# A change to a kernel

A Trainium2 kernel in raw Bass. Each change is traced through the code before it is run; then its result is given, and at the end why.

## The inputs

From the reference program:

~~~python
kernel_name = 'mk_recurrent_d1_jaxref_r8_94d95e'
~~~

The reference program's inputs, by name, type and shape:

~~~text
L0_attn_x: float32 [4, 512, 256]
L0_attn_Wq: float32 [256, 2048]
L0_attn_Wk: float32 [256, 512]
L0_attn_Wv: float32 [256, 512]
L0_attn_Wo: float32 [2048, 256]
L0_ffn_gate_w: float32 [16, 256]
L0_ffn_w_gate_up: float32 [16, 256, 352]
L0_ffn_w_down: float32 [16, 176, 256]
L0_ffn_shared_gate_up: float32 [256, 704]
L0_ffn_shared_down: float32 [352, 256]
~~~

## The kernel

This version passes the check below. Parts that the changes do not touch are left out, as marked.

~~~python
from contextlib import ExitStack
import concourse.bass as bass
from concourse import mybir
F32 = mybir.dt.float32
F16 = mybir.dt.float16
BF16 = mybir.dt.bfloat16
U32 = mybir.dt.uint32
ACT = mybir.ActivationFunctionType
ALU = mybir.AluOpType
AX = mybir.AxisListType
P = 128
B, S, D = 4, 512, 256
KC = D // P
TOK = B * S
NT = TOK // P
QT = S // P
NH, NKV, DH = 16, 4, 128
GH = NH // NKV
NG = B * NKV
E_ROUTED, INTER, TOP_K = 16, 176, 2
E_SHARED = 2
HC = INTER // 2
GU = 2 * INTER
WG, WD = KC * GU, 2 * D
WE = WG + WD
SHARED_ROWS = [min(P, E_SHARED * INTER - c * P) for c in range(-(-E_SHARED * INTER // P))]
SHARED_WG = E_SHARED * WG
SHARED_W = SHARED_WG + len(SHARED_ROWS) * D
assert SHARED_W <= E_SHARED * WE and len(SHARED_ROWS) <= 4 and SHARED_ROWS[:-1] == [P] * (len(SHARED_ROWS) - 1)
# ... lines 30 to 33 left out
PAIR = 2
PAIRS = NT // PAIR
CHUNKS = len(SHARED_ROWS)
PAIRS_FIRST = 5
SH_FIRST = PAIRS_FIRST * CHUNKS
SH_TILES = PAIRS_FIRST * PAIR
SHARED_I = E_SHARED * INTER
ROUTED_END = SH_FIRST + R_TILES
# ... lines 42 to 54 left out
LAG = 2
# ... lines 56 to 132 left out
class Step:
# ... lines 134 to 138 left out
        self.after = like - STEPS
    def projects(self, back):
        return 0 <= self.like - back < STEPS
    def done(self, back=0):
        return self.n - back + 1
    def routed(self, back=0):
        return SH_FIRST <= self.like - back < ROUTED_END
    def tile(self, back=0):
        return self.n - (back + SH_FIRST)
    def shared(self, back=0):
        m = self.like - back
        return m if m < SH_FIRST else m - R_TILES
    def pair(self, back=0):
        return self.shared(back) // CHUNKS
    def chunk(self, back=0):
        return self.shared(back) % CHUNKS
    def parity(self, back):
        return (self.tile(back) + PAIRS_FIRST) % 2 if self.routed(back) else self.pair(back) % 2
    def ring(self, of, back=0):
        return (self.like - back - SH_FIRST) % of
# ... lines 159 to 163 left out
def build(nc, x, wq, wk, wv, wo, gate_t, w_gate_up, w_down, shared_gu, shared_down, rope, ident, mask, iota, tri, rows, digits, out):
    with ExitStack() as ctx:
# ... lines 166 to 169 left out
        ident_f = sb("ident_f", [P, P], F32)
# ... lines 171 to 215 left out
        count = compare[:, E_ROUTED * E_ROUTED:E_ROUTED * (E_ROUTED + NT)].rearrange("p (e t) -> p e t", t=NT)
        mask_f, tri_f = compare[:, 0:HALF], compare[:, P:2 * P]
        slot_u = sb("slot_u", [P, NT * TOP_K], U32)
        slot_to = sb("slot_to", [P, NT, TOP_K], F32)
        tiles = sb("tiles", [P, E_ROUTED], F32)
        tiles_to = sb("tiles_to", [P, E_ROUTED], F32)
        offset = sb("offset", [P, E_ROUTED], F32)
        slot = logit
        passed = sb("passed", [P, E_ROUTED], BF16)
        tile_e = sb("tile_e", [P, 1], F32)
        tile_b = sb("tile_b", [P, 1], BF16)
        group_u = sb("group_u", [1, E_GROUPS], U32)
        meta = sb("meta", [P, R_TILES, TAGS], F32)
        second = compare[:, 0:R_TILES]
        tile_w = compare[:, R_TILES:2 * R_TILES]
        padding = compare[:, 2 * R_TILES:3 * R_TILES]
        row_u = sb("row_u", [P, R_TILES], U32)
        NSTG, SCOLS = 6, 1024
        stage = sb("stage", [P, NSTG * SCOLS], F32)
        ERING = 5
        shared_s = [sb("shared_hi", [P, SHARED_W], F16), sb("shared_lo", [P, SHARED_W], BF16)]
        ARENA = 102400
        arena = sb("arena", [P, ARENA // 4], F32)
        taken = [0]
        def carve(cols, dt):
            size = 4 if dt == F32 else 2
            a = taken[0]
            taken[0] = a + cols * size // 4
            assert taken[0] * 4 <= ARENA
            return arena[:, a:taken[0]] if dt == F32 else arena[:, a:taken[0]].bitcast(dt)
        def split(cols):
            return [carve(cols, F16), carve(cols, BF16)]
        wkv_s, wq_s = split(2 * KC * 512), split(KC * 2048)
        rot_from = taken[0]
        rot_a = [carve(S, F32) for _ in range(3)]
        rot_b = [carve(S, F32) for _ in range(3)]
        early_free = taken[0]
        qT, kT, v_s = split(GH * S), split(S), split(S)
        wo_s = split(NH * D)
        probs = [carve(PCOLS, F32) for _ in range(2)]
        pT = [split(PCOLS) for _ in range(2)]
        oT = split(2 * GH * S)
        taken[0] = 0
        expert_at = carve(E_ROUTED * WE, F32)
        expert_s = [expert_at.bitcast(F16), expert_at.bitcast(BF16)]
        xT_from = taken[0]
        xT = [split(KC * P) for _ in range(4)]
# ... lines 263 to 269 stand in the diff
        ROT_FROM = rot_from // WE
        assert EARLY_GROUPS == 5
        HI_STEPS = [5 * n // 4 for n in range(E_ROUTED - AHEAD)]
        assert HI_STEPS[-1] < SH_FIRST
        nmax = sb("nmax", [P, 2, QT], F32)
        waited = sb("waited", [P, 2, len(SCORE_UNITS)], F32)
        rsum = sb("rsum", [P, 2, QT], F32)
        rinv = sb("rinv", [P, 2, QT], F32)
        x_back = stage[:, 0:NT * D].rearrange("p (t d) -> p t d", d=D)
        back = expert_at[:, 0:NT * TOP_K * D].rearrange("p (t k d) -> p t k d", t=NT, k=TOP_K)
        xs_dram = nc.dram_tensor("xs_dram", (R_TILES * P, DX), F32).ap()
        ys_dram = nc.dram_tensor("ys_dram", ((TOP_K * NT + R_TILES) * P, D), F32).ap()
        bank = [ctx.enter_context(nc.psum_tensor(f"bank{n}", [P, 512], F32)) for n in range(8)]
        score_bank, pt_bank, o_bank, misc_bank = bank[0:3], bank[3:5], bank[5], bank[6:8]
        gu_bank, hT_bank, y_bank = bank[0:2], bank[2:4], bank[4:6]
        xnT_bank = [bank[6:8], bank[3:5]]
        idle_bank = o_bank
        late_bank = [y_bank[(PAIRS_FIRST + R_TILES) % 2], y_bank[(PAIRS_FIRST + R_TILES + 1) % 2], bank[6]]
        gate_bank = [bank[7], bank[7], bank[7], gu_bank[(STEPS + 1 - SH_FIRST) % 2], bank[7]] + late_bank
        gate_before = {1: 0, 2: 1, 4: 2}
        gate_bank.append(gu_bank[(STEPS - SH_FIRST) % 2])
        def gate_cols(part):
            return gate_bank[part][:, 0:(PARTS[part].stop - PARTS[part].start) * D]
        x_in, x_second, ident_in, const_in, tab_in, gate_in = [sem("x_in0"), sem("x_in1"), sem("x_in2")], sem("x_second"), sem("ident_in"), sem("const_in"), sem("tab_in"), sem("gate_in")
        stage_in = [sem(f"stage_in{n}") for n in range(NSTG)]
        const_cast, zeroed, filled, fill_out, mask_zero = sem("const_cast"), sem("zeroed"), sem("filled"), sem("fill_out"), sem("mask_zero")
        w_hi, w_lo, w_lo_vector = sem("w_hi"), sem("w_lo"), sem("w_lo_vector")
        var_ready, rooted, centred, squared = sem("var_ready"), sem("rooted"), sem("centred"), sem("squared")
        gate_lo, scaled, xn_first, xn_ready, xnT_ps, xnT_hi, xnT_lo = sem("gate_lo"), sem("scaled"), sem("xn_first"), sem("xn_ready"), sem("xnT_ps"), sem("xnT_hi"), sem("xnT_lo")
        rt, topped, rt_shift, rt_exp, rt_sum = sem("rt"), sem("topped"), sem("rt_shift"), sem("rt_exp"), sem("rt_sum")
        indexed, picked, differ, selected, chosen, weighed, tagged = (
            sem("indexed"), sem("picked"), sem("differ"), sem("selected"), sem("chosen"), sem("weighed"), sem("tagged"))
        scanned, ranked, held_ready, over_ready, tiles_known, offset_ready, slotted, to_sum = (
            sem("scanned"), sem("ranked"), sem("held_ready"), sem("over_ready"), sem("tiles_known"), sem("offset_ready"), sem("slotted"), sem("to_sum"))
        copied, placed, slots_out, slot_tagged = sem("copied"), sem("placed"), sem("slots_out"), sem("slot_tagged")
        aggregated, newton, rows_hi, rows_lo, rows_zero, xnT_in = sem("aggregated"), sem("newton"), sem("rows_hi"), sem("rows_lo"), sem("rows_zero"), [sem(f"xnT_in{b}") for b in range(1, B)]
        passed_known, meta_read = sem("passed_known"), sem("meta_read")
        slots_ready, tile_known = sem("slots_ready"), sem("tile_known")
        rows_ready, rows_split, scattered, rows_known = sem("rows_ready"), sem("rows_split"), sem("scattered"), sem("rows_known")
        meta_in = sem("meta_in")
        scores, maxed, exped, inverted, normed = sem("scores"), sem("maxed"), sem("exped"), sem("inverted"), sem("normed")
        normed_last = sem("normed_last")
        pt_ps, pt_hi, pt_lo = sem("pt_ps"), sem("pt_hi"), sem("pt_lo")
        pv, o_hi, o_lo = sem("pv"), sem("o_hi"), sem("o_lo")
        misc_ps, misc_free = sem("misc_ps"), sem("misc_free")
        rot_add, rot_hi, rot_lo, v_hi = sem("rot_add"), sem("rot_hi"), sem("rot_lo"), sem("v_hi")
        shared_in, shared_hi, shared_w = sem("shared_in"), sem("shared_hi"), sem("shared_w")
# ... lines 317 to 321 left out
        gu_ps, silued, hidden, hT_ps, hT_hi, hT_lo, down_ps, y_done = (
            sem("gu_ps"), sem("silued"), sem("hidden"), sem("hT_ps"), sem("hT_hi"), sem("hT_lo"), sem("down_ps"), sem("y_done"))
# ... lines 324 to 330 left out
        W_URGENT, W_VECTOR = 2, 3
# ... lines 332 to 338 left out
        def w_part(ap, half):
            if not half:
                return ap
            side = "ab".index(half)
            return ap.rearrange("p (c n) -> p c n", c=KC)[:, :, side * GH * DH // 2:(side + 1) * GH * DH // 2]
        def low_parts(part):
            return WEIGHTS_ORDER.index(part) + 1
        X_TILES = (slice(0, QT // 2), slice(QT, 2 * QT), slice(2 * QT, NT))
        LATER = [slice(b * QT, (b + 1) * QT) for b in range(1, B)]
        ROOT_D = D ** 0.5
        X_SECOND = slice(QT // 2, QT)
        x_rows = x.rearrange("b (t p) d -> p (b t) d", p=P)
        SCATTERED = 16 * TOP_K * NT
        fill = compare[:, 2 * P:2 * P + DX]
        fill_rows = fill.rearrange("p (o d) -> p o d", o=1).to_broadcast([P, FILL_TILES, DX])
        def token_tiles(b):
            return slice(b * QT, (b + 1) * QT)
        def by_half(ap):
            return ap.rearrange("p (t i) -> p t i", i=HALF)
        def rotated(n, name):
            if name == "k":
                return by_half(kT[n])
            pair, h = int(name[1]) // 2, int(name[1]) % 2
            return qT[n][:, pair * 2 * S:(pair + 1) * 2 * S].rearrange("p (t h i) -> p t h i", h=2, i=HALF)[:, :, h]
        def row_halves(t):
            return row_t[:, t, 0:D // 2].bitcast(F16), row_t[:, t, D // 2:D].bitcast(BF16)
        def o_cols(rd, j):
            return bass.ds(((rd.i + (j < 0)) % 2) * (GH * S) + j % GH // 2 * 2 * S, 2 * S)
        def outputs(n, rd, j):
            return oT[n][:, o_cols(rd, j)].rearrange("p (h t s i) -> p t s h i", h=2, s=2, i=HALF)[:, :, j % 2]
        o_rows = o_bank[:].rearrange("p (t h i) -> p t h i", h=2, i=HALF)
        SHARED_AT = (ERING - E_SHARED) * WE
        def shared_parts(half):
            middle, full = SHARED_W // 2, SHARED_W - D
            parts = ((P, 0, middle),) if half == 0 else ((P, middle, full), (SHARED_ROWS[-1], full, SHARED_W))
            return [(slice(0, rows_), slice(a, b), slice(SHARED_AT + a, SHARED_AT + b)) for rows_, a, b in parts]
        def expert_parts(e):
            st, at = e % ERING * WE, 2 * e * WE
            for rows_, a, b in ((slice(0, P), 0, WG), (slice(0, HC), WG, WE)):
                yield stage[rows_, st + a:st + b], expert_s[0][rows_, at + a:at + b], expert_s[1][rows_, at + WE + a:at + WE + b]
        TE = [P, NT, E_ROUTED]
        EM = [P, E_ROUTED, E_ROUTED]
        over = compare[:, 0:E_ROUTED * E_ROUTED].rearrange("p (e m) -> p e m", m=E_ROUTED)
        def over_t(ap):
            return ap.rearrange("p (o e) -> p o e", o=1).to_broadcast(TE)
        def ffn_cols(part):
            return slice(PARTS[part].start * D, PARTS[part].stop * D)
# ... lines 386 to 394 stand in the diff
            return [w[0:rows_, at:at + PAIR * P] for w in hT_flat]
        def vector_hi(m):
            return False
        def silu_parts(st):
            if st.routed():
                return gu_bank[st.ring(2)][:, 0:INTER], gu_bank[st.ring(2)][:, INTER:GU], sg[:, st.ring(2), 0:INTER]
            rows_, n = SHARED_ROWS[st.chunk()], PAIR * P
            gu = gu_bank[st.ring(2)]
            return gu[0:rows_, 0:n], gu[0:rows_, n:2 * n], sg[0:rows_, st.ring(2), :]
        block = ctx.enter_context(nc.Block())
        @block.sync
        def _(sp):
            x_t, x_at = x.rearrange("b (t p) d -> p (b t) d", p=P), xn_t
            def load_weights(n):
                name = W_CHUNKS[n]
                if name[0] == "o":
                    host = wo[int(name[1]) * GH * DH:(int(name[1]) + 1) * GH * DH, :].rearrange("(h p) n -> p h n", p=P)
                else:
                    host = {"k": wk, "v": wv, "q": wq}[name[0]].rearrange("(c p) n -> p c n", p=P)
                    if name[0] == "q":
                        host = host[:, :, int(name[1]) * GH * DH:(int(name[1]) + 1) * GH * DH]
                if n == NSTG + W_VECTOR:
                    sp.wait_ge(w_lo_vector, 1)
                    sp.wait_ge(w_lo, low_parts("3b"))
                elif n >= NSTG:
                    sp.wait_ge(w_lo, low_parts(str(n - NSTG)))
                sp.dma_start(w_stage(n).rearrange("p (c n) -> p c n", n=host.shape[2]), host).then_inc(stage_in[n % NSTG], 16)
            def load_x(g):
                sp.dma_start(x_at[:, X_TILES[g]], x_t[:, X_TILES[g]]).then_inc(x_in[g], 16)
            load_x(0)
            sp.dma_start(ident_f[:], ident).then_inc(ident_in, 16)
            load_weights(0)
            load_weights(1)
            sp.dma_start(tab[:], rope.rearrange("a p s -> p a s")).then_inc(tab_in, 16)
            load_x(1)
            load_weights(2)
            load_weights(3)
            for dst, host in ((mask_f, mask), (tri_f, tri), (iota_f[:], iota), (row_id[:], rows), (digit[:], digits)):
                sp.dma_start(dst, host).then_inc(const_in, 16)
            load_x(2)
            for n in range(W_FIRST, N_CHUNKS - 2):
                load_weights(n)
            sp.wait_ge(filled, 1)
            xs_tiles = xs_dram.rearrange("(t p) d -> p t d", p=P)
            for c in range(FILLS):
                n = min(FILL_TILES, R_TILES - c * FILL_TILES)
                sp.dma_start(xs_tiles[:, c * FILL_TILES:c * FILL_TILES + n], fill_rows[:, 0:n]).then_inc(fill_out, 16)
# ... lines 442 to 452 left out
            full, at = len(SHARED_ROWS) - 1, SHARED_AT + SHARED_WG
            sp.dma_start(stage[:, at:at + full * D].rearrange("p (c n) -> p c n", c=full),
                         shared_down[0:full * P, :].rearrange("(c p) n -> p c n", p=P)).then_inc(shared_in, 16)
            sp.dma_start(stage[0:SHARED_ROWS[-1], at + full * D:at + (full + 1) * D], shared_down[full * P:, :]).then_inc(shared_in, 16)
            for e in range(E_ROUTED):
# ... lines 458 to 464 left out
                sp.dma_start(stage[0:HC, at + WG:at + WE].rearrange("p (c n) -> p c n", c=2),
                             w_down[e].rearrange("(c p) n -> p c n", p=HC)).then_inc(expert_in[e % ERING], 16)
# ... lines 467 to 484 left out
            for g in range(GROUPS):
                t = slice(g * BACK, (g + 1) * BACK)
                sp.dma_start(back[:, t], ys_t[:, t]).then_inc(back_in[g], 16)
# ... lines 488 to 496 left out
        def _(pool):
# ... lines 498 to 502 left out
            def weights_lo(part):
                n, half = int(part[0]), part[1:]
                hi, lo = w_split(n)
                pool.wait_ge(w_hi, n + 1)
                pool.tensor_tensor(w_part(lo, half), w_part(w_stage(n), half), w_part(hi, half), ALU.subtract).then_inc(w_lo, 1)
# ... lines 508 to 517 left out
            def rotate_lo(name, count, bufs=ROT_BUF):
                buf = bufs[name]
                pool.wait_ge(rot_hi, count)
                pool.tensor_tensor(rotated(1, name), by_half(rot_a[buf]), rotated(0, name), ALU.subtract).then_inc(rot_lo, 1)
# ... lines 522 to 528 left out
            def split_lo(b):
                hi, lo = row_halves(token_tiles(b))
                pool.wait_ge(rows_hi, b + 1)
                pool.tensor_tensor(lo, xn_t[:, token_tiles(b), :], hi, ALU.subtract).then_inc(rows_lo, 1)
# ... lines 533 to 553 left out
            def shared_lo(half):
                pool.wait_ge(shared_hi, half + 1)
                for rows_, to, at in shared_parts(half):
                    ins = pool.tensor_tensor(shared_s[1][rows_, to], stage[rows_, at], shared_s[0][rows_, to], ALU.subtract)
                ins.then_inc(shared_w, 1)
            def expert_lo(e):
                pool.wait_ge(expert_hi, e + 1)
                for src, hi, lo in expert_parts(e):
                    ins = pool.tensor_tensor(lo, src, hi, ALU.subtract)
                ins.then_inc(expert_low, 1)
            def refine_roots(part):
                at, done = LATER[part], 5 * part
# ... lines 566 to 568 left out
                pool.wait_ge(newton, done + 1)
                pool.tensor_tensor(r, r, v, ALU.mult).then_inc(newton, 1)
                pool.wait_ge(newton, done + 2)
                pool.tensor_scalar(r, r, -0.5, 1.5, ALU.mult, ALU.add).then_inc(newton, 1)
                pool.wait_ge(newton, done + 3)
                pool.tensor_tensor(inv, inv, r, ALU.mult).then_inc(newton, 1)
                pool.wait_ge(newton, done + 4)
                pool.tensor_tensor(shift[:, at], mv[:, at, 0], inv, ALU.mult).then_inc(newton, 1)
                pool.wait_ge(newton, done + 5)
# ... lines 578 to 587 left out
            def read_tags():
                pool.wait_ge(meta_in, 16)
                pool.tensor_scalar(padding, meta[:, :, 3], 0.0, None, ALU.is_lt)
                pool.tensor_tensor(tile_w, meta[:, :, 1], meta[:, :, 0], ALU.subtract)
                pool.tensor_tensor(second, meta[:, :, 3], own_slot, ALU.subtract).then_inc(meta_read, 1)
# ... lines 593 to 601 left out
            def shift_logits():
                pool.wait_ge(topped, QT)
                pool.tensor_tensor(prob[:], logit[:], top[:, :, 0:1].to_broadcast(TE), ALU.subtract).then_inc(rt_shift, 1)
            def choose():
# ... lines 606 to 608 left out
                for n in range(TOP_K):
                    ins = pool.tensor_tensor(pick[n], over_t(iota_f[:, 0:E_ROUTED]), topf[:, :, n:n + 1].to_broadcast(TE), ALU.subtract)
# ... lines 611 to 619 left out
            def rank_sums():
                pool.wait_ge(scanned, 1)
                pool.tensor_tensor(count, total[:], count, ALU.subtract).then_inc(offset_ready, 1)
                pool.wait_ge(offset_ready, 1)
                pool.tensor_tensor(slot[:], slot[:], count.rearrange("p e t -> p t e"), ALU.add).then_inc(offset_ready, 1)
            def tag():
# ... lines 626 to 633 left out
                pool.tensor_tensor(held[:], ends[:, 1:E_ROUTED + 1], ends[:, 0:E_ROUTED], ALU.subtract).then_inc(held_ready, 1)
                pool.wait_ge(held_ready, 1)
                pool.tensor_tensor(over, held[:].rearrange("p (e o) -> p e o", o=1).to_broadcast(EM),
                                   steps128[:].rearrange("p (o m) -> p o m", o=1).to_broadcast(EM), ALU.subtract).then_inc(over_ready, 1)
            def slots():
                pool.wait_ge(tiles_known, 1)
                pool.tensor_tensor(offset[:], tiles_to[:], tiles[:], ALU.subtract).then_inc(offset_ready, 1)
# ... lines 641 to 643 left out
                pool.tensor_tensor(offset[:], offset[:], ends[:, 0:E_ROUTED], ALU.subtract).then_inc(offset_ready, 1)
# ... lines 645 to 728 left out
            def add_pair(g):
                t = ffn_rows(g)
                pool.wait_ge(back_in[g], 16)
                pool.tensor_tensor(back[:, t, 0, :], back[:, t, 0, :], back[:, t, 1, :], ALU.add).then_inc(pair_sum, 1)
# ... lines 733 to 743 left out
        def _(act):
# ... lines 745 to 747 left out
            act.copy(gate_s[0][:], gate_f[:].rearrange("p c e -> p (c e)")).then_inc(const_cast, 1)
            def weights_hi(n):
                act.wait_ge(stage_in[n % NSTG], 16 * (n // NSTG + 1))
                act.copy(w_split(n)[0], w_stage(n)).then_inc(w_hi, 1)
# ... lines 752 to 756 left out
            def split_hi(b):
# ... lines 758 to 761 left out
                act.copy(row_halves(token_tiles(b))[0], xn_t[:, token_tiles(b), :]).then_inc(rows_hi, 1)
            def xnT_hi_part(side, c):
                at, n = c * TOK + side * S // 2, S // 2
                act.wait_ge(xnT_ps, side * KC + c + 1)
                act.copy(xnT[0][:, at:at + n], xnT_bank[side][c][:, 0:n]).then_inc(xnT_hi, 1)
# ... lines 767 to 777 left out
            def rotate_hi(name, count, bufs=ROT_BUF):
                act.wait_ge(rot_add, count)
                act.copy(rotated(0, name), by_half(rot_a[bufs[name]])).then_inc(rot_hi, 1)
            def value_hi(rd):
                act.wait_ge(misc_ps, rd.item("v"))
                act.copy(v_s[0], misc_bank[rd.bank("v")][:]).then_inc(v_hi, 1)
# ... lines 784 to 797 left out
            def probs_hi(h, j, units):
                for u in units:
                    at, cols = PT_UNIT_COLS[u]
                    act.wait_ge(pt_ps, h * 3 + u + 1)
                    act.copy(pT[j % 2][0][:, at:at + cols], pt_bank[(3 * j + u) % 2][:, 0:cols]).then_inc(pt_hi, 1)
            def count_passed():
# ... lines 804 to 806 left out
                act.copy(tile_b[:], tile_e[:]).then_inc(tile_known, 1)
            def slots_in():
                act.wait_ge(slots_ready, 1)
                act.copy(slot_u[:], slot_to[:].rearrange("p t n -> p (t n)")).then_inc(slots_out, 1)
            def output_hi(rd, j):
                act.wait_ge(pv, rd.head(j) + 1)
                act.copy(outputs(0, rd, j), o_rows).then_inc(o_hi, 1)
# ... lines 814 to 823 left out
            act.copy(mask_b[:, S - HALF:S], mask_f).then_inc(const_cast, 1)
            act.copy(tri_b[:], tri_f).then_inc(const_cast, 1)
            act.copy(digit_b[:], digit[:, 0:E_GROUPS]).then_inc(const_cast, 1)
# ... lines 827 to 835 left out
            def expert_hi_part(e):
# ... lines 837 to 841 left out
                for src, hi, lo in expert_parts(e):
                    ins = act.copy(hi, src)
                ins.then_inc(expert_hi, 1)
            def shared_hi_part(half):
                act.wait_ge(shared_in, 16 * (KC + 2))
                for rows_, to, at in shared_parts(half):
                    ins = act.copy(shared_s[0][rows_, to], stage[rows_, at])
# ... lines 849 to 889 left out
                            rotate_hi(f"q{j - 1}", rd.rot(f"q{j - 1}"))
                        probs_hi(rd.head(j), j, (2,))
                        divide_last(h, par)
                    if (rd.early, j) in WEIGHTS_HI_AT:
                        weights_hi(WEIGHTS_HI_AT[rd.early, j])
                    if rd.early == SCATTER_FROM and j == 0:
                        slots_in()
                    if rd.early == SCATTER_FROM and j == 2:
                        count_passed()
                    if rd.late and j == 1:
                        shared_hi_part(1)
                    if rd.last and j == 2:
                        expert_hi_part(2)
                output_hi(rd, 1)
                rows_ahead(rd, 3)
                if not rd.last:
                    rotate_hi("k", rd.rot("k"))
                probs_hi(rd.head(3), 3, (0, 1))
                rows_ahead(rd, 4)
                output_hi(rd, 2)
                if rd.last:
                    expert_hi_part(3)
                else:
                    rotate_hi("q2", rd.rot("q2"))
                    exponentials(rd.head(GH), 0)
                probs_hi(rd.head(3), 3, (2,))
                if not rd.last:
                    divide_last(rd.head(GH), 0)
                if (rd.early, 3) in WEIGHTS_HI_AT:
                    weights_hi(WEIGHTS_HI_AT[rd.early, 3])
            round_(Round(0, "first"))
            for n in range(1, LOOP_FROM):
                round_(Round(n))
            with act.Fori(LOOP_FROM, LOOP_TO) as i:
                round_(Round(i))
            round_(Round(LOOP_TO))
            round_(Round(LATE, "late"))
            round_(Round(NG - 1, "last"))
            output_hi(EPILOGUE, -1)
            for e in range(4, AHEAD):
                expert_hi_part(e)
            def step(st):
                n = st.n
                if st.gu:
                    act.wait_ge(gu_ps, n + 1)
                    gate_ps, up_ps, to = silu_parts(st)
# ... lines 936 to 945 stand in the diff
                    if st.like - LAG - SH_FIRST >= 4:
                        act.wait_ge(ys_out[st.ring(4, LAG)], stored_rows(st))
                    act.activation(ys[:, st.ring(4, LAG), :], y_bank[st.parity(LAG)][:, 0:D], ACT.Copy,
                                   scale=tile_w[:, bass.ds(m, 1)]).then_inc(ys_ready, 1)
                if st.like == SH_FIRST - 2:
                    act.wait_ge(meta_read, 4)
                    act.copy(row_u[:], second).then_inc(rows_known, 1)
                if st.like in HI_STEPS:
                    expert_hi_part(HI_STEPS.index(st.like) + AHEAD)
                if st.after in END_GATES:
                    gate(END_GATES[st.after])
            def gate(g):
                if g < EARLY_GROUPS:
                    act.wait_ge(ffn_sum, g + 1)
                    if g in gate_before:
                        act.wait_ge(gated, gate_before[g] + 1)
                    y = y_sb[:, ffn_cols(g)]
                else:
                    act.wait_ge(late_sum, g - EARLY_GROUPS + 1)
                    y = gate_cols(g)
                act.activation(gate_cols(g), y, ACT.Silu).then_inc(gate_act, 1)
            def stored_rows(st):
                m = st.tile(LAG)
                return (m - st.ring(4, LAG)) * 4
            ffn_steps(step)
            for g in range(len(END_GATES), len(PARTS)):
                gate(g)
        @block.vector
        def _(dve):
            chain = [0]
            def then(ins):
                chain[0] += 1
                ins.then_inc(rt, 1)
                dve.wait_ge(rt, chain[0])
            def first_statistics():
                for t in range(QT):
                    if t == 0:
                        dve.wait_ge(x_in[0], 16)
                    if t == X_SECOND.start:
                        dve.wait_ge(x_second, 16)
                    ins = dve.bn_stats(stats[:, t, :], xn_t[:, t, :])
                ins.then_inc(aggregated, 1)
            def aggregates():
                dve.wait_ge(aggregated, 1)
                for t in range(QT):
                    ins = dve.bn_aggr(mv[:, t, :], stats[:, t, :])
# ... lines 992 to 1004 left out
            def normalise_first():
                for t in range(QT):
                    dve.tensor_scalar(xn_t[:, t, :], xn_t[:, t, :], mv[:, t, 0:1], rstd[:, t:t + 1],
                                      ALU.subtract, ALU.mult).then_inc(xn_first, 1)
            def xnT_lo_part(side, c):
                at, n = c * TOK + side * S // 2, S // 2
                dve.wait_ge(xnT_hi, side * KC + c + 1)
                dve.tensor_tensor(xnT[1][:, at:at + n], xnT_bank[side][c][:, 0:n], xnT[0][:, at:at + n], ALU.subtract).then_inc(xnT_lo, 1)
# ... lines 1013 to 1017 left out
            dve.tensor_tensor(gate_s[1][:], gate_f[:].rearrange("p c e -> p (c e)"), gate_s[0][:], ALU.subtract).then_inc(gate_lo, 1)
# ... lines 1019 to 1085 left out
            def value_lo(rd):
                dve.wait_ge(v_hi, rd.i + 1)
                dve.tensor_tensor(v_s[1], misc_bank[rd.bank("v")][:], v_s[0], ALU.subtract).then_inc(misc_free, 1)
# ... lines 1089 to 1101 left out
            def probs_lo(h, j, units):
                for u in units:
                    at, cols = PT_UNIT_COLS[u]
                    dve.wait_ge(pt_hi, h * 3 + u + 1)
                    dve.tensor_tensor(pT[j % 2][1][:, at:at + cols], pt_bank[(3 * j + u) % 2][:, 0:cols], pT[j % 2][0][:, at:at + cols],
                                      ALU.subtract).then_inc(pt_lo, 1)
            def output_lo(rd, j):
                dve.wait_ge(o_hi, rd.head(j) + 1)
                dve.tensor_tensor(outputs(1, rd, j), o_rows, outputs(0, rd, j), ALU.subtract).then_inc(o_lo, 1)
# ... lines 1111 to 1135 left out
            hi, lo = w_split(W_VECTOR)
            dve.wait_ge(w_hi, W_VECTOR + 1)
            dve.tensor_tensor(w_part(lo, "a"), w_part(w_stage(W_VECTOR), "a"), w_part(hi, "a"), ALU.subtract).then_inc(w_lo_vector, 1)
# ... lines 1139 to 1217 left out
                if (rd.early, 3) in LOGITS_AT:
                    logits(rd, LOGITS_AT[rd.early, 3])
                if rd.early == 8:
                    tile_groups(rd)
                if not rd.last:
                    row_max(rd.head(GH), 0)
                output_lo(rd, 2)
                rope("q3", None if rd.last else (rd.head(GH), 0))
                probs_lo(rd.head(3), 3, (2,))
                if not rd.first:
                    add_projection(rd, 3)
            round_(Round(0, "first"))
            for n in range(1, LOOP_FROM):
                round_(Round(n))
            with dve.Fori(LOOP_FROM, LOOP_TO) as i:
                round_(Round(i))
            round_(Round(LOOP_TO))
            round_(Round(LATE, "late"))
            round_(Round(NG - 1, "last"))
            output_lo(EPILOGUE, -1)
            for q in range(QT):
                add_projection(EPILOGUE, q)
            def add_shared(g):
                t = ffn_rows(g)
                y = y_sb[:, ffn_cols(g)].rearrange("p (t d) -> p t d", d=D)
                dve.wait_ge(y_done, g + 1)
                dve.wait_ge(pair_sum, g + 1)
                dve.tensor_tensor(y, y, back[:, t, 0, :], ALU.add).then_inc(ffn_sum, 1)
            def multiply(g):
                s = s_sb[:, ffn_cols(g)]
                if g == 0:
                    dve.wait_ge(misc_free, ATTENTION_ITEMS)
                dve.wait_ge(gate_act, g + 1)
                dve.tensor_tensor(s, gate_cols(g), s, ALU.mult).then_inc(gated, 1)
            def add_x(g):
                s = s_sb[:, ffn_cols(g)].rearrange("p (t d) -> p t d", d=D)
                dve.wait_ge(x_again, 16)
                dve.wait_ge(gated, g + 1)
                dve.tensor_tensor(s, s, x_back[:, ffn_rows(g), :], ALU.add).then_inc(late_out, 1)
            def end_parts(n):
                if n in END_SUMS:
                    add_shared(END_SUMS[n])
                if n in END_PRODUCTS:
                    multiply(END_PRODUCTS[n])
            def step(st):
                n = st.n
                if st.gu:
                    dve.wait_ge(silued, n + 1)
                    gate_ps, up_ps, silu = silu_parts(st)
                    dve.tensor_tensor(hidden_of(st, 0), up_ps, silu, ALU.mult).then_inc(hidden, 1)
# ... lines 1268 to 1274 stand in the diff
                if st.y and st.like - LAG < SH_FIRST and st.chunk(LAG) == CHUNKS - 1:
                    d = st.pair(LAG)
                    dve.wait_ge(scattered, SCATTERED)
                    dve.wait_ge(down_ps, st.done(LAG))
                    dve.tensor_copy(y_sb[:, d * PAIR * D:(d + 1) * PAIR * D], y_bank[st.parity(LAG)][:, 0:PAIR * D]).then_inc(y_done, 1)
                end_parts(st.after)
            ffn_steps(step)
            add_shared(EARLY_GROUPS - 1)
            for g in range(len(END_PRODUCTS), EARLY_GROUPS):
                multiply(g)
            multiply(EARLY_GROUPS)
            multiply(EARLY_GROUPS + 1)
            add_x(EARLY_GROUPS)
            add_x(EARLY_GROUPS + 1)
            for g in range(EARLY_GROUPS + 2, len(PARTS)):
                multiply(g)
                add_x(g)
        @block.tensor
        def _(pe):
            def keep_busy(times):
                for _ in range(times):
                    pe.matmul(idle_bank[:, 0:P], ones_b[:], ones_b[:], start=True, stop=True)
            pe.wait_ge(zeroed, 2)
            keep_busy(BUSY_START)
            pe.wait_ge(ident_in, 16)
            for q in range(QT):
                pe.wait_ge(xn_first, q + 1)
                for c in range(KC):
                    side, at = q // 2, q % 2 * P
                    ins = pe.transpose(xnT_bank[side][c][:, at:at + P], xn_t[:, q, c * P:(c + 1) * P], ident_f[:])
                    if q % 2 == 1:
                        ins.then_inc(xnT_ps, 1)
                keep_busy(BUSY_END if q == QT - 1 else BUSY_ROW)
            def router(rd, b):
                pe.wait_ge(gate_lo, 1)
                if b > 0:
                    pe.wait_ge(xnT_in[b - 1], 16 * QT)
                pe.wait_ge(misc_free, rd.item(f"g{b}") - 2)
                ps = misc_bank[rd.bank(f"g{b}")]
                for q in range(QT):
                    at = b * S + q * P
                    for c in range(KC):
                        for n, (a, m) in enumerate(PASSES):
                            ins = pe.matmul(ps[:, q * E_ROUTED:(q + 1) * E_ROUTED], xnT[a][:, c * TOK + at:c * TOK + at + P],
                                            gate_s[m][:, c * E_ROUTED:(c + 1) * E_ROUTED],
                                            start=(c == 0 and n == 0), stop=(c == KC - 1 and n == 2))
# ... lines 1321 to 1335 left out
            def project(rd, name):
# ... lines 1337 to 1341 left out
                if name == "k":
                    chunk, w = NKV * DH, [t[:, bass.ds(g * DH, NKV * DH + DH)] for t in wkv_s]
                else:
                    chunk, w = GH * DH, [t[:, bass.ds(g * (KC * GH * DH) + int(name[1]) * DH, GH * DH + DH)] for t in wq_s]
                for c in range(KC):
                    for n, (a, m) in enumerate(PASSES):
                        ins = pe.matmul(ps[:], w[a][:, c * chunk:c * chunk + DH], tokens[m][:, c * TOK:c * TOK + S],
                                        start=(c == 0 and n == 0), stop=(c == KC - 1 and n == 2))
                ins.then_inc(misc_ps, 1)
            def project_values(rd):
# ... lines 1352 to 1354 left out
                chunk = NKV * DH
                tokens = [t[:, bass.ds(b * S, TOK + S)] for t in xnT]
                w = [t[:, bass.ds(KC * chunk + g * DH, chunk + DH)] for t in wkv_s]
                for q in range(QT):
                    for c in range(KC):
                        for n, (a, m) in enumerate(PASSES):
                            ins = pe.matmul(ps[:, q * DH:(q + 1) * DH], tokens[a][:, c * TOK + q * P:c * TOK + (q + 1) * P],
                                            w[m][:, c * chunk:c * chunk + DH],
# ... lines 1363 to 1377 left out
            def transpose_probs(h, j, units, first):
                for u in units:
# ... lines 1380 to 1383 left out
                    for kt, col in PT_UNITS[u]:
                        for qt in range(kt, QT):
                            if u == 0 and qt == QT - 1:
                                pe.wait_ge(normed_last, h + 1)
                            ins = pe.transpose(pt_bank[(3 * j + u) % 2][:, col + (qt - kt) * P:col + (qt - kt + 1) * P],
                                               probs[j % 2][:, P_AT[qt] + kt * P:P_AT[qt] + (kt + 1) * P], ident_f[:])
# ... lines 1390 to 1496 left out
            weigh_values(EPILOGUE, -1)
            early_heads, last_head = range(GH - 2), range(GH - 2, GH)
            for q in range(2):
                project_out(EPILOGUE, q, early_heads)
            for q in range(2):
                project_out(EPILOGUE, q, last_head)
            for q in range(2, QT):
                project_out(EPILOGUE, q)
            experts = [None]
            def load_experts(st):
                experts[0] = pe.value_load(group_u[0:1, bass.ds(st.tile() // GROUP, 1)], min_val=0, max_val=E_ROUTED ** (GROUP + LAG) - 1)
            def weights(st, back=0):
                k = st.ring(GROUP, back)
                before = st.routed(st.ring(GROUP)) and k > st.ring(GROUP)
                e = experts[0] // E_ROUTED ** (k + LAG - (GROUP if before else 0)) % E_ROUTED
                return [w[:, bass.ds(e * (2 * WE) + n * WE, WE)] for n, w in enumerate(expert_s)]
            def step(st):
                n = st.n
                if st.like == SH_FIRST:
                    pe.wait_ge(misc_free, TILES_KNOWN)
                if st.ring(GROUP) == 0 and st.routed():
                    load_experts(st)
                if st.gu:
                    gu = gu_bank[st.ring(2)]
                    if st.like == 0:
                        pe.wait_ge(shared_w, 2)
                    if st.like >= 2:
                        pe.wait_ge(hidden, n - 1)
                    if st.routed():
                        if st.like == SH_FIRST:
                            pe.wait_ge(expert_low, E_ROUTED)
                        pe.wait_ge(xs_in[st.ring(4)], (st.tile() - st.ring(4)) * 4 + 16)
                        w = weights(st)
                        for c in range(KC):
                            for p, (a, b) in enumerate(PASSES):
                                ins = pe.matmul(gu[:, 0:GU], xT[st.ring(4)][a][:, c * P:(c + 1) * P], w[b][:, c * GU:(c + 1) * GU],
                                                start=(c == 0 and p == 0), stop=(c == KC - 1 and p == 2))
                    else:
                        rows_, t = SHARED_ROWS[st.chunk()], st.pair() * PAIR * P
                        for side in range(2):
                            for c in range(KC):
                                at = c * 2 * SHARED_I + side * SHARED_I + st.chunk() * P
                                for p, (a, b) in enumerate(PASSES):
                                    ins = pe.matmul(gu[0:rows_, side * PAIR * P:(side + 1) * PAIR * P], shared_s[b][:, at:at + rows_],
                                                    xnT[a][:, c * TOK + t:c * TOK + t + PAIR * P],
                                                    start=(side == 0 and c == 0 and p == 0), stop=(side == 1 and c == KC - 1 and p == 2))
# ... lines 1543 to 1553 stand in the diff
                    if not st.routed(LAG + 2):
                        pe.wait_ge(y_done, PAIRS_FIRST - 1 + st.tile(LAG))
                    else:
                        pe.wait_ge(ys_ready, st.tile(LAG) - 1)
                    y, at = y_bank[st.parity(LAG)][:, 0:D], st.ring(4, LAG) * PAIR * P
                    pe.wait_ge(hT_hi, st.done(LAG))
                    for p, (a, b) in enumerate(PASSES):
                        if p == 2:
                            pe.wait_ge(hT_lo, st.done(LAG))
                        for c in range(2):
                            ins = pe.matmul(y, hT_flat[a][0:HC, at + c * P:at + (c + 1) * P], w[b][0:HC, WG + c * D:WG + (c + 1) * D],
                                            start=(c == 0 and p == 0), stop=(c == 1 and p == 2))
                    ins.then_inc(down_ps, 1)
                elif st.y:
                    pair, chunk, late = st.pair(LAG), st.chunk(LAG), st.like - LAG >= ROUTED_END
                    if late and pair < PAIRS_FIRST + 2:
                        pe.wait_ge(ys_ready, R_TILES - 1 + pair - PAIRS_FIRST)
                    elif late and pair == PAIRS - 1:
                        pe.wait_ge(hidden, STEPS - 1)
                    elif not late and pair >= 2:
                        pe.wait_ge(y_done, pair - 1)
                    rows_, at, down = SHARED_ROWS[chunk], st.ring(4, LAG) * PAIR * P, SHARED_WG + chunk * D
                    pe.wait_ge(hT_hi, st.done(LAG))
                    for p, (a, b) in enumerate(PASSES):
                        if p == 2:
                            pe.wait_ge(hT_lo, st.done(LAG))
                        for t in range(PAIR):
                            y = late_cols(pair * PAIR + t) if late else y_bank[st.parity(LAG)][:, t * D:(t + 1) * D]
                            own = t == 0 or pair == PAIRS - 1
                            ins = pe.matmul(y, hT_flat[a][0:rows_, at + t * P:at + (t + 1) * P], shared_s[b][0:rows_, down:down + D],
                                            start=(chunk == 0 and p == 0 and own), stop=(chunk == CHUNKS - 1 and p == 2 and t == PAIR - 1 and not late))
                    ins.then_inc(down_ps, 1)
                if STEPS <= st.like:
                    add_routed(EARLY_GROUPS + st.like - STEPS)
                if st.like == STEPS + LAG - 1:
                    for part in range(EARLY_GROUPS + LAG, len(PARTS)):
                        add_routed(part)
            def late_cols(t):
                if t == NT - 1:
                    return gate_cols(len(PARTS) - 1)
                return gate_bank[t // BACK][:, t % BACK * D:(t % BACK + 1) * D]
            def add_routed(g):
                pe.wait_ge(back_in[PARTS[g].start // BACK], 16)
                for k in range(TOP_K):
                    ins = pe.matmul(gate_cols(g).rearrange("p (t d) -> p t d", d=D), ident_f[:], back[:, ffn_rows(g), k, :],
                                    start=False, stop=(k == TOP_K - 1))
# ... lines 1600 to 1639 left out
~~~

## The check

Each version is built for the chip and then run in the instruction-level simulator with its race detector on. The run must end, and the outputs must be finite and agree with the reference within bounds. A version can fail by a data race, a semaphore race, a deadlock, NaN or inf, wrong values, a read of memory that it has not written, or a refusal by the build. The simulator fills memory that was never written with NaN and refuses most reads of bytes that still belong to an earlier tile.

## Change 1, to the kernel above

~~~diff
--- before.py
+++ after.py
@@ -263,7 +263,7 @@
         xT_all = [arena[:, xT_from + r * KC * P:xT_from + (r + 1) * KC * P].bitcast(BF16) for r in range(4)]
         ys = carve(4 * D, F32).rearrange("p (r d) -> p r d", r=4)
         sg = carve(2 * PAIR * P, F32).rearrange("p (r n) -> p r n", r=2)
-        hid = carve(4 * PAIR * P, F32)
+        hid = carve(4 * INTER, F32)
         hT = [w.rearrange("p (r n) -> p r n", r=4) for w in split(4 * 2 * P)]
         hT_flat = [w.rearrange("p r n -> p (r n)") for w in hT]
         AHEAD = early_free // WE
@@ -386,9 +386,11 @@
         def ffn_rows(part):
             return PARTS[part]
         def hidden_of(st, back):
-            rows_, n = (P, INTER) if st.routed(back) else (SHARED_ROWS[st.chunk(back)], PAIR * P)
-            at = st.ring(4, back) * PAIR * P
-            return hid[0:rows_, at:at + n]
+            if st.routed(back):
+                return hid[:, st.ring(4, back) * INTER:(st.ring(4, back) + 1) * INTER]
+            return hT_bank[st.ring(2, back)][0:SHARED_ROWS[st.chunk(back)], 0:PAIR * P]
+        def split_from(st):
+            return hT_bank[st.ring(2, 1)][0:HC if st.routed(1) else SHARED_ROWS[st.chunk(1)], 0:PAIR * P]
         def hidden_split(st):
             rows_ = HC if st.routed(1) else SHARED_ROWS[st.chunk(1)]
             at = st.ring(4, 1) * PAIR * P
@@ -936,10 +938,10 @@
                     act.activation(to, gate_ps, ACT.Silu).then_inc(silued, 1)
                 if st.t and st.routed(1):
                     act.wait_ge(hT_ps, st.tile(1) + 1)
-                    act.copy(hidden_split(st)[0], hT_bank[st.parity(1)][0:HC, 0:2 * P]).then_inc(hT_hi, 1)
+                    act.copy(hidden_split(st)[0], split_from(st)).then_inc(hT_hi, 1)
                 elif st.t and not vector_hi(st.like - 1):
                     act.wait_ge(hidden, st.done(1))
-                    act.copy(hidden_split(st)[0], hidden_of(st, 1)).then_inc(hT_hi, 1)
+                    act.copy(hidden_split(st)[0], split_from(st)).then_inc(hT_hi, 1)
                 if st.y and st.routed(LAG):
                     m = st.tile(LAG)
                     act.wait_ge(down_ps, st.done(LAG))
@@ -1268,7 +1270,7 @@
                 if st.t:
                     hi, lo = hidden_split(st)
                     dve.wait_ge(hT_hi, st.done(1))
-                    dve.tensor_tensor(lo, hT_bank[st.parity(1)][0:HC, 0:2 * P] if st.routed(1) else hidden_of(st, 1), hi, ALU.subtract).then_inc(hT_lo, 1)
+                    dve.tensor_tensor(lo, split_from(st), hi, ALU.subtract).then_inc(hT_lo, 1)
                 if st.gu and vector_hi(st.like):
                     dve.wait_ge(hidden, st.done())
                     dve.tensor_copy(hidden_split(Step(n + 1, n + 1))[0], hidden_of(st, 0)).then_inc(hT_hi, 1)
@@ -1543,11 +1545,10 @@
                     ins.then_inc(gu_ps, 1)
                 if st.t and st.routed(1):
                     pe.wait_ge(hidden, st.done(1))
-                    if st.routed(1 + 2):
-                        pe.wait_ge(hT_lo, st.done(1 + 2))
-                    at = st.ring(4, 1) * PAIR * P
+                    pe.wait_ge(hT_lo, st.done(1 + 2))
+                    at = st.ring(4, 1) * INTER
                     for c in range(2):
-                        ins = pe.transpose(hT_bank[st.parity(1)][0:HC, c * P:(c + 1) * P], hid[:, at + c * HC:at + (c + 1) * HC], ident_f[:])
+                        ins = pe.transpose(hT_bank[st.ring(2, 1)][0:HC, c * P:(c + 1) * P], hid[:, at + c * HC:at + (c + 1) * HC], ident_f[:])
                     ins.then_inc(hT_ps, 1)
                 if st.y and st.routed(LAG):
                     w = weights(st, LAG)
~~~

### Trace

1. The diff, in order.
 - `hid` shrinks from `4 * PAIR * P` = 1024 to `4 * INTER` = 704 fp32 columns, so `hT`, carved after it, moves down 320 columns.
 - `hidden_of` puts routed products in `hid` at stride 176 and shared products in PSUM `hT_bank[st.ring(2, back)]`. The new `split_from` names the PSUM source of the hi/lo split.
 - ACT's two copies and DVE's subtract read `split_from(st)`.
 - PE's transposes wait `hT_lo` unconditionally, use stride INTER, and target `hT_bank[st.ring(2, 1)]` instead of `parity(1)`.

2. Constants. INTER is 176, HC 88, SHARED_ROWS [128, 128, 96], CHUNKS 3 and SH_FIRST 15. `hT_bank = bank[2:4]`. `ring(2)` of like 0 is (0-15)%2 = 1, bank 3; like 1 takes bank 2; like 13 bank 2; like 14 bank 3; like 15, the first routed tile, bank 2. Banks alternate by step, across both kinds of step.

3. Arena space. WE = 704 + 512 = 1216, so `expert_at` ends at 19456, `xT` at 20480, `ys` at 21504 and `sg` at 22016. `hid` is now 22016 to 22720, hT hi 22720 to 23232, hT lo 23232 to 23744, under the 25600 of the arena. `AHEAD` comes from `early_free`, which is carved earlier and does not move.

4. Does the moved `hT` land on attention data still in use? The early carve gives wkv 2048 and wq 4096 columns, `rot_a` and `rot_b` to 9216, qT to 11264, kT to 11776, v to 12288 and wo to 16384. PCOLS is in left-out lines; `oT` takes 4096 columns of whatever follows. Some overlap with `oT` must therefore be allowed for. Its last readers are PE's `project_out(EPILOGUE, ...)` matmuls, ahead of `gu` of step 0 in PE's program. The Trainium skill's TensorE page says matmuls start and complete in program order. `gu_ps` 1 therefore follows those reads; ACT's silu waits `gu_ps`, DVE's product waits `silued`, and the hT copy waits `hidden`. Any placement of `hid` and `hT` in this stretch is safe from the attention phase.

5. Operand legality of the shared product: `dve.tensor_tensor(hidden_of(st, 0), up_ps, silu, ALU.mult)` has one PSUM input, an SBUF `sg` input, and an fp32 PSUM output. The PSUM page allows VectorE 4-byte writes and at most one PSUM tensor input. The output is 256 columns, 1 KiB of a 2 KiB bank. The subtract also has one PSUM input, with hi and lo in SBUF.

6. Shapes. A shared split has `split_from` [rows, 256] against `hidden_split` [rows, 256]. A routed one is [88, 256] on both sides. The routed product is [128, 176] against `up_ps` `INTER:GU`, also 176. PE reads `hid[:, at + c*88 : at + (c+1)*88]` with at = ring·176, the bytes DVE wrote; at ring 3 the end is 704, exactly the buffer. No unwritten column is read.

7. First trip: banks 2 and 3 were previously untouched by FFN work until like 16, and now DVE writes bank 3 at step 0 and bank 2 at step 1. Bank 3 is `pt_bank[0]`. Its last use in the last round is head 3 unit 1, (9+1)%2 = 0. DVE's own `probs_lo` reads it after `dve.wait_ge(pt_hi, h * 3 + u + 1)`, so PE's transposes and ACT's copy have both finished. DVE's write comes later in a strict FIFO.

8. Bank 2 is `score_bank[2]`, read by row maxima and exponentials. Could a last ACT exponential still read it at step 1? The transposed probabilities come from normalised exponentials, and DVE has waited on `pt_hi` for the last head before the FFN begins. DVE's step 1 also waits `silued` 2, and ACT, a strict FIFO, issues that after all its attention work. PE's score matmuls precede the exponentials. That closes bank 2.

9. Middle shared trip, n = 6 (bank 3) and n = 8 (bank 3). DVE runs hidden(6), lo(5); hidden(7), lo(6); hidden(8), lo(7). ACT reads bank 3 for hi(6) after `act.wait_ge(hidden, st.done(1))` = 7. DVE's lo(6) waits `hT_hi` 7, so ACT has left bank 3, and then lo(6) precedes hidden(8) on DVE's own queue. Overlap of hi(6) with hidden(7) or lo(5) is bank 3 against bank 2. No two engines share a bank. The read-after-write from hidden(6) to lo(6) passes through two semaphores.

10. Into routed: PE at n = 16 transposes tile 0 to bank 2 and waits `hT_lo` ≥ done(3) = 14, meaning lo(13), the last reader of shared data in bank 2. At n = 17 it waits 15, lo(14), the last reader of bank 3. Under the old condition `st.routed(1 + 2)` both waits were absent; the new form supplies them. Lo(13) needs only PE work through step 13 or so, so no cycle arises. In steady state tile m waits lo(m-2), as before.

11. Out of routed: the first late shared step L is written by DVE to the bank of tile L-2. DVE ran lo(L-2) at step L-1, after `hT_hi`, after `hT_ps`, so PE and ACT are done there. PE's transpose of tile L-1 is in the other bank. After it PE makes no more `hT_bank` transposes, because they sit under `st.routed(1)`.

12. Ring reuse in `hid`: DVE writes slot m%4 again at m+4, after its lo(m), which follows `hT_ps` of m, so PE's read is over. If steps are rolled in a loop, `gu_bank[st.ring(2)]` and `st.ring(4)` already demand a period divisible by 4.

13. Other users of banks 2 and 3 late on: `gate_bank` and `late_bank` name banks 0, 1, 4 to 7 only, `y_bank` is 4 and 5, and `idle_bank` is 5. `y_bank` keeps `parity`, on both PE and its readers. Written-bits do not matter for DVE data that no matmul accumulates onto.

14. `vector_hi` returns False, so the `tensor_copy` from `hidden_of` never runs. Semaphore counts are unchanged: one `hidden`, one `hT_hi` and one `hT_lo` per step.

15. Weighing: no fault was found. The riskiest new access is PE's transpose at n = 16 and 17 into banks DVE filled, closed by the unconditional `pe.wait_ge(hT_lo, st.done(1 + 2))`; next is DVE's early write to bank 2, closed by the `pt_hi` and `silued` waits. The forecast is that the version passes.

Verdict before the run: it passes the check (chance of passing: 91 in 100).

### Result

The version failed with a data race.

~~~text
RaceCondition: Single-core race (core 0)
WRITE(bank3) without proper synchronization with prior op READ(bank3) which is DVE instruction #1422, but this WRITE is only synchronized with DVE instructions through #1420.
Prior Instruction I-4966 : DVE TensorTensor wait:S[hT_hi]>=1 out=[dt.bfloat16@arena_set+46720:[[51200, 128], [1, 256]]] in=[dt.float32@bank3_set:[[512, 128], [1, 256]], dt.float16@arena_set+45696:[[51200, 128], [1, 256]]] op=AluOpType.subtract  update:S[hT_lo]++1
Current Instruction I-4968 : DVE TensorTensor wait:S[silued]>=3 out=[dt.float32@bank3_set:[[512, 96], [1, 256]]] in=[dt.float32@bank1_set+256:[[512, 96], [1, 256]], dt.float32@arena_set+21760:[[25600, 96], [1, 256]]] op=AluOpType.mult  update:S[hidden]++1
~~~

## Trying a fix

The prior read, DVE #1422, is the split of step 0: it waits `hT_hi` 1 and subtracts from bank3. The racing write is the product of step 2 (`silued` 3, 96 rows), which `hidden_of` now sends to `ring(2)` 1, bank3 again. Queue order on DVE, on which trace steps 9 and 11 lean, is no completion. The product's chain through `silued`, `gu_ps`, then PE's `hidden` wait for n - 1 = 1 reaches only step 0's product, #1420. PE waits for `hT_lo` 1 only after the `gu` matmuls of step 2. The four-slot `hid` had one step more. One repair is to make every shared product wait for `hT_lo` n - 1; before the product, one wait serves early steps and late shared steps, which follow routed tiles.

~~~diff
--- before.py
+++ after.py
@@ -1265,4 +1265,6 @@
                 n = st.n
                 if st.gu:
+                    if st.like >= 2 and not st.routed():
+                        dve.wait_ge(hT_lo, st.done(2))
                     dve.wait_ge(silued, n + 1)
                     gate_ps, up_ps, silu = silu_parts(st)
~~~

The new wait counts n - 1 splits, so the read two steps back has completed before its bank is overwritten, and that split had already waited for ACT's copy. DVE issues it in the preceding step, so the wait cannot deadlock, and no count changes. Routed products go to `hid` and need no wait. What remains at risk is a second race at the moved `hT` or the late boundary; the printed chains close both, so passing is likely. Chance of passing: 88 in 100.

The patched version passed the check.

The pass bears out that `hT_lo` at n - 1 closes the race; on a chip it was not run. The wait cures the fault, giving up DVE's freedom to begin a product before the split two steps back completes. "had one step more" is wrong for reuse: `hid` came round two steps later. "make every shared product wait" is too wide: those of steps 0 and 1 need none. "the printed chains close both" says too much: `ffn_steps`, which orders the steps, and the body of `project_out` are in left-out lines. The late boundary was not tested without the wait.

## Why change 1 failed

The deciding rule is the checker's, shown by its message: overwriting a bank needs an explicit drain or a wait, its own or one reached through other engines, that covers the completion of the earlier read, even when one engine does both. Before the change, hidden(n) needed only lo(n-4) complete, and PE's y part of step n-1, ahead of gu(n), had waited for lo(n-3). The runs do not show whether a chip would be harmed: the stale data that the Trainium skill's VectorE page reports comes from same-engine reads after writes, and the pair here is a write after a read.

The trace in hindsight. Step 9 went wrong. It visited the same kind of pair, two steps apart in one bank, and closed it with "lo(6) precedes hidden(8) on DVE's own queue", taking issue order for completion order. Tracing `dve.wait_ge(silued, n + 1)` back through PE would have shown which split DVE is known to have completed: lo(n-3), by PE's y part of step n-1, and not lo(n-2).

Step 11 repeats the assumption where the first late shared step reuses the bank of tile L-2: "DVE ran lo(L-2) at step L-1" gives no completion. That is likely a second instance, since the failing run did not reach that point; the patched version covers it, because its condition is `st.like >= 2 and not st.routed()`.

Step 7 also rests on "a strict FIFO" for DVE's write after `probs_lo`. That reason is insufficient, though the message names no such pair and the patched version passed with those lines as they were. Step 12 holds: DVE only writes `hid` now, PE's transposes are its only readers, and `pe.wait_ge(hidden, n - 1)` covers DVE's earlier write of the slot. The waits of step 10 guard PE's transposes only.

To carry over. When a buffer's ring shrinks, as here from four slots to two banks, recount which completion the next writer has waited for, even when reader and writer are both on VectorE: queue order did not satisfy this checker.
